# A change to a kernel

A Trainium2 kernel in Tile. Each change is traced through the code before it is run; then its result is given, and at the end why.

## The inputs

From the reference program:

~~~python
kernel_name = 'mk_decoder_postln_d2_seqx_r4_9e67c5'
~~~

The reference program's inputs, by name, type and shape:

~~~text
x: float32 [16, 128, 256]
ctx_1024: float32 [16, 128, 256]
fside_BxSxS2_0: float32 [16, 128, 128]
mask_SxS2_ik0: int32 [128, 128]
L0_attn_gate_norm_w: float32 [256]
L0_attn_gate_w: float32 [8, 256]
L0_attn_shared_gate_w: float32 [1024, 256]
L0_attn_shared_down_w: float32 [256, 512]
L0_attn_expert_gate_w: float32 [8, 1024, 256]
L0_attn_expert_down_w: float32 [8, 256, 512]
L0_xattn_Wq: float32 [256, 256]
L0_xattn_bq: float32 [256]
L0_xattn_Wk: float32 [256, 256]
L0_xattn_bk: float32 [256]
L0_xattn_Wv: float32 [256, 256]
L0_xattn_bv: float32 [256]
L0_xattn_Wo: float32 [256, 256]
L0_xattn_bo: float32 [256]
L0_xattn_distance_scaling: float32 []
L0_ffn_kernel: float32 [256, 256]
L0_ffn_bias: float32 [256]
L0_ffn_a: float32 [256, 16]
L0_ffn_b: float32 [16, 256]
L1_attn_norm_w: float32 [256]
L1_attn_in_proj_w: float32 [256, 1288]
L1_attn_conv_w: float32 [768, 4]
L1_attn_conv_b: float32 [768]
L1_attn_dt_bias: float32 [8]
L1_attn_A_log: float32 [8]
L1_attn_D: float32 [8]
L1_attn_ssm_norm_w: float32 [512]
L1_attn_out_proj_w: float32 [512, 256]
L1_attn_scorer_w1: float32 [256, 64]
L1_attn_scorer_w2: float32 [64, 1]
L1_attn_summ_w: float32 [256, 64]
L1_attn_q_w: float32 [256, 64]
L1_attn_k_w: float32 [64, 64]
L1_attn_v_w: float32 [64, 256]
L1_attn_gate_w: float32 [512, 256]
L1_xattn_W_q: float32 [256, 1024]
L1_xattn_W_k: float32 [256, 1024]
L1_xattn_W_v: float32 [256, 1024]
L1_xattn_W_o: float32 [1024, 256]
L1_ffn_gate_w: float32 [8, 256]
L1_ffn_w_gate: float32 [8, 1024, 256]
L1_ffn_w_up: float32 [8, 1024, 256]
L1_ffn_w_down: float32 [8, 256, 1024]
~~~

## The kernel

This version passes the check below. Parts that the changes do not touch are left out, as marked.

~~~python
from contextlib import ExitStack
from types import SimpleNamespace
import concourse.bass as bass
import concourse.tile as tile
from concourse import mybir
from concourse.masks import make_identity
F32 = mybir.dt.float32
F16 = mybir.dt.float16
BF16 = mybir.dt.bfloat16
I32 = mybir.dt.int32
U32 = mybir.dt.uint32
AF = mybir.ActivationFunctionType
# ... lines 13 to 17 left out
NB = 16
# ... lines 19 to 50 left out
    def new(self, pool, shape, dtype, tag, bufs=None):
        return pool.tile(shape, dtype, name=tag, tag=tag, bufs=bufs)
# ... lines 53 to 75 left out
    def transposed(self, ps, dst, tiles, tag, scale=None):
# ... lines 77 to 86 left out
NE = 8
# ... lines 88 to 92 left out
def stage0(K, early, ahead, late, late_dram, context):
    tc, nc = K.tc, K.nc
    x = K.x
    with ExitStack() as ctx:
        wp = ctx.enter_context(tc.tile_pool(name="s0_w", bufs=3))
        keep = ctx.enter_context(tc.tile_pool(name="s0_keep", bufs=1))
        work = ctx.enter_context(tc.tile_pool(name="s0_work", bufs=2))
        small = ctx.enter_context(tc.tile_pool(name="s0_small", bufs=4))
        dram = ctx.enter_context(tc.tile_pool(name="s0_dram", bufs=1, space=DRAM))
        ps = ctx.enter_context(tc.tile_pool(name="s0_ps", bufs=2, space=PSUM))
        ctx.enter_context(tc.manual_schedule())
        raw, made, held = {}, {}, {}
# ... lines 105 to 110 left out
        halves = [(what, i) for what in "kv" for i in range(2)]
# ... lines 112 to 124 left out
        xT = []
        for g in range(4):
            t = K.new(wp, [P, KD, 4 * P], F32, "q", bufs=5)
            nc.sync.dma_start(t, K.ins["xT"].rearrange("(k p) n -> p k n", p=P)[:, :, 4 * g * P:4 * (g + 1) * P])
            xT.append(t)
# ... lines 130 to 150 left out
        at = K.new(keep, [P, NE], F32, "at")
# ... lines 152 to 167 left out
        def weights(e):
# ... lines 169 to 175 left out
            back = K.new(small, [P, 2], F32, "w_back", bufs=10)
            made[e] = (q[0], q[1][:, 0, :].rearrange("p (k n) -> p k n", n=D), back)
# ... lines 178 to 190 left out
            def means():
                nc.vector.tensor_tensor(back, held[e], parts, ALU.mult)
                nc.vector.tensor_scalar(back, back, 1e-5, None, ALU.max)
                nc.vector.reciprocal(s, back)
# ... lines 195 to 230 left out
        def logits(g):
# ... lines 232 to 235 left out
            for k in range(KD):
                nc.tensor.matmul(
                    held["lgT"][32 * g:32 * g + 32, :], gwp[:, k, :], xT[g][:, k, :], start=(k == 0), stop=(k == KD - 1),
# ... lines 239 to 354 left out
        groups, tiles = [], []
# ... lines 356 to 405 left out
        pg, py, sg, h, pt, hT, po = {}, {}, {}, {}, {}, {}, {}
# ... lines 407 to 443 left out
        def turn(n):
            pt[n] = K.new(ps, [P, 4, P], F32, "ps_t")
            for k in range(4):
                nc.tensor.transpose(pt[n][:, k, :], h[n][:, k * P:(k + 1) * P], K.ident)
# ... lines 448 to 477 left out
        def out_of(bank, to, on_vector):
            t = K.new(work, [P, 512], F32, "kv", bufs=3)
# ... lines 480 to 559 left out
        for n in range(2, 9):
            job(n, next, route, None)
# ... lines 562 to 569 left out
        for n in range(N + 3):
# ... lines 571 to 588 left out
            if 0 < n <= N:
                turn(n - 1)
# ... lines 591 to 600 left out
            for f, args in jobs.get(n, ()):
# ... lines 602 to 609 left out
            if n >= 4:
                for tag in ("ps_k", "ps_g") if n + 2 >= N else ("ps_k",):
                    held["tag"] = tag
                    b = next(made_banks, None)
# ... lines 614 to 617 left out
        assert next(made_banks, None) is None
# ... lines 619 to 652 left out
        K.load(pool, n, [P, KD, D], rearr="(k p) n -> p k n", p=P)
# ... lines 654 to 656 left out
        K.load(pool, n, [P, KD], rearr="(k p) -> p k", p=P) for n in ("l0x_bq", "l0x_bk", "l0x_bv")
# ... lines 658 to 662 left out
def stage1(K, w, w2, ctxT, room, after_experts):
    tc, nc = K.tc, K.nc
    x = K.x
    with ExitStack() as ctx:
        keep = ctx.enter_context(tc.tile_pool(name="s1_keep", bufs=1))
        grp = ctx.enter_context(tc.tile_pool(name="s1_grp", bufs=2))
        work = ctx.enter_context(tc.tile_pool(name="s1_work", bufs=2))
        small = ctx.enter_context(tc.tile_pool(name="s1_small", bufs=4))
        ps = ctx.enter_context(tc.tile_pool(name="s1_ps", bufs=4, space=PSUM))
# ... lines 672 to 703 left out
        nc.vector.tensor_reduce(am, w2.kernel, AX.XY, ALU.max, apply_absolute_value=True)
# ... lines 705 to 712 left out
        s, pss, m, pt, ts, qT, xT = {}, {}, {}, {}, {}, {}, {}
        t, tT, pd, ri, po, oT, py, r, mv, rs, yT = ({} for _ in range(11))
# ... lines 715 to 730 left out
        def turn(g):
            xT[g] = K.new(grp, [P, KD, 512], F32, "xT")
            for k in range(KD):
                px = K.new(ps, [P, 512], F32, "ps_m")
                for i in range(4):
                    nc.tensor.transpose(px[:, i * P:(i + 1) * P], x[4 * g + i][:, k * P:(k + 1) * P], K.ident)
                yield px, xT[g][:, k, :], None
        def queries(g, c):
# ... lines 739 to 741 left out
            for k in range(KD):
                nc.tensor.matmul(pq, w.q[:, k, c * P:(c + 1) * P], xT[g][:, k, :], start=(k == 0), stop=(k == 1))
# ... lines 744 to 893 left out
        out_of(list(turn(0)))
        values(2)
        for c in range(KD):
            out_of(queries(0, c))
# ... lines 898 to 902 left out
        for n in range(NB + 4):
# ... lines 904 to 940 left out
            if prev:
                exp(n - 1, 1, range(6, 8))
                sums = added(n - 1)
                next(sums)
# ... lines 945 to 961 left out
            if prev:
                next(sums)
                next(sums)
                next(sums, None)
# ... lines 966 to 975 left out
            if g < 3 and i == 1:
                banks = list(turn(g + 1))
            elif g < 3 and i > 1:
                banks = list(queries(g + 1, i - 2))
# ... lines 980 to 1002 left out
    w.kernel = K.load(pool, "l0f_kernel", [P, KD, D], rearr="(k p) n -> p k n", p=P)
# ... lines 1004 to 1007 left out
SH = 8
# ... lines 1009 to 1014 left out
SLOTS = 50
# ... lines 1016 to 1055 left out
def ssm(K, w, m):
    tc, nc = K.tc, K.nc
    x = K.x
    with ExitStack() as ctx:
        grp = ctx.enter_context(tc.tile_pool(name="s3_grp", bufs=2))
        work = ctx.enter_context(tc.tile_pool(name="s3_work", bufs=2))
        small = ctx.enter_context(tc.tile_pool(name="s3_small", bufs=2))
        ps = ctx.enter_context(tc.tile_pool(name="s3_ps", bufs=2, space=PSUM))
# ... lines 1064 to 1099 left out
        W = [P, NB, SH]
        dt = K.new(grp, W, F32, "dt", bufs=1)
        da = K.new(grp, W, F32, "da", bufs=1)
        def steps():
# ... lines 1104 to 1117 left out
            v = K.new(small, W, F32, "v", bufs=1)
# ... lines 1119 to 1123 left out
            e = K.new(small, W, F32, "e", bufs=1)
            nc.scalar.activation(e, v, AF.Abs)
            nc.scalar.activation(e, e, AF.Exp, scale=-1.0)
            u = K.new(small, W, F32, "u", bufs=1)
            nc.vector.tensor_scalar(u, e, 1.0, None, ALU.add)
            lost = K.new(small, W, F32, "lost", bufs=1)
# ... lines 1130 to 1136 left out
            nc.vector.tensor_tensor(da, dt, w.a.unsqueeze(1).to_broadcast(W), ALU.mult)
# ... lines 1138 to 1229 left out
        def ranked(g):
            mine = slice(4 * g, 4 * g + 4)
            W = [P, 4, P]
            diag = K.new(work, W, F32, "acc")
            nc.vector.tensor_tensor(
                diag, K.ident.unsqueeze(1).to_broadcast(W), m.score[:, mine].unsqueeze(2).to_broadcast(W), ALU.mult,
            )
            prow = K.new(ps, W, F32, "ps_m", bufs=3)
# ... lines 1238 to 1244 left out
        def counted(g):
            mine = slice(4 * g, 4 * g + 4)
            W = [P, 4, P]
# ... lines 1248 to 1251 left out
            nc.vector.tensor_tensor(
                own, m.row[:, mine, :], m.key[:, mine].unsqueeze(2).to_broadcast(W), ALU.is_equal,
            )
            nc.vector.tensor_tensor(own, own, K.lower.unsqueeze(1).to_broadcast(W), ALU.mult)
# ... lines 1256 to 1278 left out
        for n in range(NB + 3):
# ... lines 1280 to 1301 left out
            if n > 2 and (n - 3) % 4 == 3:
                ranked((n - 3) // 4)
                for k in {6: (0,), 10: (1,), 18: (2, 3)}.get(n, ()):
                    counted(k)
def memory(K, w, m, kv):
    tc, nc = K.tc, K.nc
    x = K.x
    with ExitStack() as ctx:
        one = ctx.enter_context(tc.tile_pool(name="s3m_one", bufs=1, side="right"))
        work = ctx.enter_context(tc.tile_pool(name="s3m_work", bufs=2, side="right"))
        small = ctx.enter_context(tc.tile_pool(name="s3m_small", bufs=4, side="right"))
        ps = ctx.enter_context(tc.tile_pool(name="s3m_ps", bufs=2, space=PSUM))
        ctx.enter_context(tc.manual_schedule(engines={mybir.EngineType.PE}))
        parts = kv.parts(kv.ahead)
        def meanwhile(n):
            for _ in range(n):
                next(parts, None)
# ... lines 1319 to 1326 left out
        W = [P, NB // 2, SLOTS]
        for i in range(2):
            mine = slice(i * NB // 2, (i + 1) * NB // 2)
            ph = pick[:, mine, :]
            nc.vector.tensor_tensor(
                ph, iota.unsqueeze(1).to_broadcast(W), rank[:, mine].unsqueeze(2).to_broadcast(W), ALU.is_equal,
            )
            nc.vector.tensor_tensor(ph, ph, valid[:, mine].unsqueeze(2).to_broadcast(W), ALU.mult)
# ... lines 1335 to 1347 left out
        nc.tensor.matmul(ptot, K.ones, sums, start=True, stop=True)
# ... lines 1349 to 1352 left out
        some = K.new(small, [P, 1], F32, "some")
        nc.vector.tensor_scalar(some, count, 0.0, 0.5, ALU.is_gt, ALU.mult)
        nc.vector.tensor_tensor(cond, cond, some, ALU.mult)
# ... lines 1356 to 1363 left out
        H = [P, 8, SLOTS]
        for i in range(2):
            ph = prob[:, 8 * i:8 * i + 8, :]
            pl = K.new(ps, H, F32, "ps_m")
# ... lines 1368 to 1370 left out
            nc.vector.tensor_tensor(ph, pl, off.unsqueeze(1).to_broadcast(H), ALU.add)
            t = K.new(small, [P, 8], F32, "sm")
            nc.vector.tensor_reduce(t, ph, AX.X, ALU.max)
            nc.vector.tensor_tensor(ph, ph, t.unsqueeze(2).to_broadcast(H), ALU.subtract)
# ... lines 1375 to 1378 left out
            nc.vector.tensor_tensor(ph, ph, t.unsqueeze(2).to_broadcast(H), ALU.mult)
# ... lines 1380 to 1409 left out
        kv.rest = parts
# ... lines 1411 to 1430 left out
class Early4:
    def __init__(self, K, pool):
        self.K = K
        self.k, self.v = (
            {i: K.new(pool, [P, 4 * 2 * P], F32, f"{t}{i}") for i in range(2 * Context4.ahead, NB)} for t in "kv"
        )
    def banks(self, what, half, w, ctxT, new):
        nc, G = self.K.nc, Context4.G
        for g in range(Context4.ahead, NB // G):
            for i in range(2):
                b = G * g + i
                bank = new()
                if what == "k":
                    to = self.k[2 * g + half][:, 512 * i:512 * i + 512]
                    for j in range(2):
                        at = slice((2 * i + j) * P, (2 * i + j + 1) * P)
                        for k in range(KD):
                            nc.tensor.matmul(
                                bank[:, 2 * P * j:2 * P * (j + 1)], w[:, k, at], ctxT[:, k, G * g * P:G * (g + 1) * P],
# ... lines 1450 to 1458 left out
class Context4:
    G = 2
    ahead = 3
    def __init__(self, K, w, ctxT, ring, ps, early):
        self.K, self.w, self.ctxT, self.ring, self.ps, self.early = K, w, ctxT, ring, ps, early
# ... lines 1464 to 1472 left out
    def project(self, dst, wt, src, scale):
        K, nc = self.K, self.K.nc
        for c in range(0, NC, 2):
            pq = K.new(self.ps, [P, 2, self.G * P], F32, "ps_m")
# ... lines 1477 to 1486 left out
    def keys(self, g):
        n = self.G * P
# ... lines 1489 to 1491 left out
        K, nc = self.K, self.K.nc
# ... lines 1493 to 1503 left out
    def parts(self, pairs):
        for g in range(pairs):
            yield from self.keys(g)
            for i in range(self.G):
                yield from self.values(self.G * g + i)
def all_of(parts):
    for _ in parts:
        pass
def stage4(K, w, kv, r5, res):
    tc, nc = K.tc, K.nc
    x = K.x
    with ExitStack() as ctx:
        keep = ctx.enter_context(tc.tile_pool(name="s4_keep", bufs=1))
        grp = ctx.enter_context(tc.tile_pool(name="s4_grp", bufs=2))
        work = ctx.enter_context(tc.tile_pool(name="s4_work", bufs=2))
        small = ctx.enter_context(tc.tile_pool(name="s4_small", bufs=4))
        ps = ctx.enter_context(tc.tile_pool(name="s4_ps", bufs=2, space=PSUM))
# ... lines 1521 to 1524 left out
        G = kv.G
        xT, qT, s, m, t, pt, po, oT, py, r, mv, rs = ({} for _ in range(12))
        kT, v = kv.kT, kv.v
        def turn(g):
            xT[g] = K.new(grp, [P, KD, G * P], F32, "xT", bufs=1)
            px = K.new(kv.ps, [P, KD, G * P], F32, "ps_m")
            for k in range(KD):
                for i in range(G):
                    nc.tensor.transpose(px[:, k, i * P:(i + 1) * P], x[G * g + i][:, k * P:(k + 1) * P], K.ident)
            nc.scalar.copy(xT[g], px)
        def queries(g):
            qT[g] = [K.new(grp, [P, 4, 2 * P], F32, f"qT{j}") for j in range(2)]
            yield from kv.project(qT[g], w.q, xT[g], HK ** -0.5)
        def half(b, j):
            return s[b][:, 8 * j:8 * j + 8, :]
        def scores(b, j):
            g, at = divmod(b, G)
            mine = slice(at * P, at * P + P)
            if j == 0:
                s[b] = K.new(work, [P, NH, P], F32, "s")
            pss = K.new(ps, [P, 2, 4, P], F32, "ps_s")
            for c in range(4):
                for i in range(2):
                    rows = slice(64 * i, 64 * i + 64)
                    nc.tensor.matmul(
                        pss[:, i, c, :], qT[g][j][rows, c, mine], kT[g][j][rows, c, mine], start=True, stop=True,
                    )
            nc.vector.tensor_tensor(
                half(b, j), pss.rearrange("p r c k -> p (r c) k"), hide.unsqueeze(1).to_broadcast([P, 8, P]), ALU.add,
            )
            m[j] = K.new(small, [P, 8], F32, f"m{j}", bufs=2)
            nc.vector.tensor_reduce(m[j], half(b, j), AX.X, ALU.max, negate=True)
            t[j] = K.new(small, [P, 8], F32, f"t{j}", bufs=2)
        def exp(b, j, which):
            for i in which:
                at = half(b, j)[:, i, :]
                nc.scalar.activation(at, at, AF.Exp, bias=m[j][:, i:i + 1], accum_out=t[j][:, i:i + 1])
        def weighted(b, j):
            nc.vector.reciprocal(t[j], t[j])
            nc.gpsimd.tensor_tensor(half(b, j), half(b, j), t[j].unsqueeze(2).to_broadcast([P, 8, P]), ALU.mult)
        def turn_weights(b, i):
            pt[i] = K.new(ps, [P, 4, P], F32, "ps_t")
            for j in range(4):
                nc.tensor.transpose(pt[i][:, j, :], s[b][:, 4 * i + j, :], K.ident)
        def turned(b, i):
            (nc.vector.tensor_copy if i % 2 else nc.scalar.copy)(s[b][:, 4 * i:4 * i + 4, :], pt[i])
        def attend4(b, j):
            if j == 0:
                oT[b] = K.new(work, [P, NC, P], F32, "oT")
            po[j] = K.new(ps, [P, 4, P], F32, "ps_t")
            for c in range(4):
                for i in range(2):
                    nc.tensor.matmul(
                        po[j][64 * i:64 * i + 64, c, :], v[b][:, 2 * (4 * j + c) + i, :], s[b][:, 8 * j + 4 * i + c, :],
                        start=True, stop=True,
                    )
            nc.scalar.copy(oT[b][:, 4 * j:4 * j + 4, :], po[j])
        def product(b):
            py[b] = K.new(kv.ps, [P, D], F32, "ps_m")
            for c in range(NC):
                nc.tensor.matmul(py[b], oT[b][:, c, :], w.o[c // 4][:, c % 4, :], start=(c == 0), stop=(c == NC - 1))
        def residual(b):
            r[b] = K.new(work, [P, D], F32, "r")
            nc.vector.tensor_tensor(r[b], x[b], py[b], ALU.add)
            st = K.new(small, [P, 6], F32, "ln_st")
            nc.vector.bn_stats(st, r[b])
            mv[b] = K.new(small, [P, 2], F32, "ln_mv")
            nc.vector.bn_aggr(mv[b], st)
            rs[b] = K.new(small, [P, 1], F32, "ln_rs")
            K.rsqrt(small, rs[b], mv[b][:, 1:2], 1.0, 1e-5, "ln_t")
        def normed(b):
            nc.vector.tensor_scalar(x[b], r[b], mv[b][:, 0:1], rs[b], ALU.subtract, ALU.mult)
        asked = {}
        def some(held, at, make, n):
            if at not in held:
                held[at] = make(at)
            for _ in range(n):
                next(held[at])
                yield
        def fillers(n):
            if n < 2:
                for _ in range((3, 100)[n]):
# ... lines 1607 to 1615 stand in the diff
            if i == 0:
                hid.append(K.new(work, [P, NH, P], F32, "s").rearrange("p (c t) q -> p c (t q)", t=2))
            pss = K.new(ps, [P, 2, 2, H * TOK], F32, "ps_s")
            res.hidden(
                first, 0, range(2 * i, 2 * i + 2), slice(0, H * TOK), pss[:, 0], pss[:, 1], hid[0][:, 2 * i:2 * i + 2, :],
            )
        def first_down(g):
            pss = K.new(ps, [P, 2, 4, P], F32, "ps_s").rearrange("p i c q -> p (i c q)")
            y = K.new(work, [P, D], F32, "y5")
            res.down(first, 0, g, pss[:, :D], y, lambda c: hid[0][:, c, g * P:(g + 1) * P])
        hid = []
        turn(0)
        for _ in queries(0):
            pass
        turn(1)
        for n in range(NB):
            old, last = n > 0, n > 1
            g, i = divmod(n, G)
            parts = fillers(n)
            scores(n, 0)
            exp(n, 0, range(8))
# ... lines 1637 to 1653 stand in the diff
                turn_weights(n - 1, 0)
                turned(n - 1, 0)
            next(parts, None)
            if n in (11, 12):
                next(early)
            exp(n, 1, range(3, 6))
            if old:
                turn_weights(n - 1, 1)
# ... lines 1662 to 1667 stand in the diff
            exp(n, 1, range(6, 8))
            if old:
                turn_weights(n - 1, 2)
                turned(n - 1, 2)
            next(parts, None)
            if old:
# ... lines 1674 to 1679 stand in the diff
            all_of(parts)
            if old:
                attend4(n - 1, 1)
            if n == 12:
                next(early)
            if i == 1 and g + kv.ahead < NB // G:
                kv.fetch_keys(g + kv.ahead)
            if old and n - 1 + G * kv.ahead < NB:
                kv.fetch_values(n - 1 + G * kv.ahead)
            if n == 13:
                first = load5(
                    K, 0, lambda i, shape: K.new(kv.ring, [P, 4, 2 * P], F32, "ring").rearrange("p c n -> p (c n)")
                    if len(shape) == 2 else K.new(kv.ring, [P, 4, 2 * P], F32, "ring"),
                )
        b = NB - 1
        turn_weights(b, 0)
        turned(b, 0)
        product(b - 1)
        residual(b - 1)
        turn_weights(b, 1)
        turned(b, 1)
        r5.turn(b - 2, small, kv.ps)
        turn_weights(b, 2)
        turned(b, 2)
        normed(b - 1)
        first_hidden(0)
        turn_weights(b, 3)
        turned(b, 3)
        r5.gauge(b - 2, kv.ps)
        attend4(b, 0)
        r5.turn(b - 1, small, kv.ps)
        attend4(b, 1)
        first_hidden(1)
        product(b)
        residual(b)
        first_hidden(2)
        normed(b)
        r5.turn(b, small, kv.ps)
        r5.gauge(b - 1, kv.ps)
        r5.gauge(b, kv.ps)
        next(late)
        next(late)
        first_hidden(3)
        for _ in range(5):
            next(late)
        first_down(0)
# ... lines 1726 to 1732 stand in the diff
def load5(K, e, tile):
    w = SimpleNamespace()
    w.gate, w.up, w.down = [], [], []
    for i, (n, dst) in enumerate((("l1f_gateT", w.gate), ("l1f_upT", w.up))):
        for k in range(KD):
            t = tile(2 * i + k, [P, FI])
            K.nc.sync.dma_start(t, K.ins[n][e][k * P:(k + 1) * P, :])
            dst.append(t)
    for i in range(2):
        t = tile(4 + i, [P, 4, D])
        K.nc.sync.dma_start(t, K.ins["l1f_downT"][e].rearrange("(k p) n -> p k n", p=P)[:, 4 * i:4 * i + 4, :])
        w.down.append(t)
    return w
class Routes:
    def __init__(self, K, pool):
        self.K = K
        self.gw = K.load(pool, "l1f_gate_wT", [P, KD, NE], rearr="(k p) e -> p k e", p=P)
# ... lines 1750 to 1756 stand in the diff
        for k in range(KD):
            nc.tensor.transpose(pt[:, k, :], K.x[b][:, k * P:(k + 1) * P], K.ident)
        self.xT[b] = K.new(work, [P, KD, P], F32, "xT5", bufs=2)
        nc.scalar.copy(self.xT[b], pt)
    def gauge(self, b, ps):
        K, nc = self.K, self.K.nc
        pa = K.new(ps, [P, NE], F32, "ps_m")
        for k in range(KD):
            nc.tensor.matmul(pa, self.xT[b][:, k, :], self.gw[:, k, :], start=(k == 0), stop=(k == KD - 1))
        nc.vector.tensor_copy(self.aff[:, b, :], pa)
    def choose(self, a, e, work, ps):
        K, nc = self.K, self.K.nc
        n = (e - a) * NE
        aff = self.aff[:, a:e, :]
        W = [P, e - a, NE]
        t = K.new(work, W[:2], F32, f"sm{a}", bufs=2)
        nc.vector.tensor_reduce(t, aff, AX.X, ALU.max)
        nc.vector.tensor_tensor(aff, aff, t.unsqueeze(2).to_broadcast(W), ALU.subtract)
        nc.scalar.activation(aff, aff, AF.Exp)
        yield
        t = K.new(work, W[:2], F32, f"sm{a}", bufs=2)
        nc.vector.tensor_reduce(t, aff, AX.X, ALU.add)
        nc.vector.reciprocal(t, t)
        nc.vector.tensor_tensor(aff, aff, t.unsqueeze(2).to_broadcast(W), ALU.mult)
        yield
        pt = K.new(ps, [n, P], F32, "ps_m")
        nc.tensor.transpose(pt, aff.rearrange("p b e -> p (b e)"), K.ident)
        left = K.new(work, [P, P], F32, "left5", bufs=1)[:n]
        nc.vector.tensor_copy(left, pt)
        for _ in range(TOK // 8):
            yield
            best = K.new(work, [P, 8], F32, "best5", bufs=2)[:n]
            nc.vector.max(best, left)
            nc.vector.match_replace(left, best, left, -1.0)
        sel = K.new(work, [P, P], F32, "sel5", bufs=1)[:n]
        nc.vector.tensor_scalar(sel, left, 0.0, None, ALU.is_lt)
        nc.vector.tensor_tensor_scan(left, K.ones[:n, :], sel, 0.0, ALU.mult, ALU.add)
        nc.vector.tensor_tensor(left, left, sel, ALU.mult)
        nc.vector.tensor_scalar(left, left, 1.0, None, ALU.subtract)
        yield
        pt = K.new(ps, [P, n], F32, "ps_m")
        nc.tensor.transpose(pt, left, K.ident[:n, :n])
# ... lines 1799 to 1813 stand in the diff
        nc.scalar.copy(self.xin[:, :, :, b * TOK:(b + 1) * TOK], pg)
    def ways(self, g, work, ps, ring):
        K, nc = self.K, self.K.nc
        back = K.new(ring, [P, 4, 2 * P], F32, "half", bufs=4).rearrange("p i (j t) -> p i j t", j=2)
        self.back.append(back)
        for i in range(0, 4, 2):
            pb = K.new(ps, [P, 2, 2, P], F32, "ps_m")
            for j in range(2):
                b = 4 * g + i + j
                gated = K.new(work, [P, NE, TOK], F32, "gated", bufs=2)
                nc.gpsimd.tensor_tensor(
                    gated, self.hot(b, work), self.aff[:, b, :].unsqueeze(2).to_broadcast([P, NE, TOK]), ALU.mult,
                )
                for k in range(2):
                    nc.tensor.transpose(
                        pb[:, j, k, :], gated[:, 4 * k:4 * k + 4, :].rearrange("p e t -> p (e t)"), K.ident,
                    )
            nc.vector.tensor_copy(back[:, i:i + 2, :, :], pb)
class Results:
    def __init__(self, K, r, ring):
        self.K, self.r, self.ring = K, r, ring
    def hidden(self, w, e, chunks, cols, pg, pu, h):
        nc = self.K.nc
        for m, ps in ((w.gate, pg), (w.up, pu)):
            for j, c in enumerate(chunks):
                for k in range(KD):
                    nc.tensor.matmul(
                        ps[:, j, :], m[k][:, c * P:(c + 1) * P], self.r.xin[:, k, e, cols],
                        start=(k == 0), stop=(k == KD - 1),
                    )
        nc.scalar.activation(h, pg, AF.Silu)
        nc.vector.tensor_tensor(h, h, pu, ALU.mult)
    def down(self, w, e, g, pd, y, rows):
        K, nc = self.K, self.K.nc
        for c in range(FI // P):
            nc.tensor.matmul(pd, rows(c), w.down[c // 4][:, c % 4, :], start=(c == 0), stop=(c == FI // P - 1))
        nc.scalar.copy(y, pd)
        if e % 4 == 0:
            if g == 0:
                self.y = []
            self.y.append(K.new(self.ring, [P, 4, D], F32, "ring"))
        at = slice(e % 4 * TOK, e % 4 * TOK + TOK)
        for i in range(4):
            nc.sync.dma_start(self.y[g][at, i, :], y[i * TOK:i * TOK + TOK, :])
def stage5(K, r, res, wp, first, out, ring):
    tc, nc = K.tc, K.nc
    x = K.x
    with ExitStack() as ctx:
        work = ctx.enter_context(tc.tile_pool(name="s5_work", bufs=2))
        small = ctx.enter_context(tc.tile_pool(name="s5_small", bufs=4))
        ps = ctx.enter_context(tc.tile_pool(name="s5_ps", bufs=2, space=PSUM))
        def tile_of(i, shape):
            return K.new(wp, shape, F32, f"w5_{i}")
        weights = [first, load5(K, 1, tile_of)]
        for e in range(NE):
            w = weights[e]
            hid = []
            n = 2 if e == 0 else 1
            wide = NB * TOK // n
            for c in range(0, FI // P, n):
                pg, pu = (K.new(ps, [P, n, wide], F32, t) for t in ("ps_g", "ps_m"))
                h = K.new(work, [P, n, wide], F32, "h", bufs=12)
                res.hidden(w, e, range(c, c + n), slice(NB * TOK - wide, NB * TOK), pg, pu, h)
                hid += [h[:, j, :] for j in range(n)]
            if e + 2 < NE:
                weights.append(load5(K, e + 2, tile_of))
            for g in range(4 - 4 // n, 4):
                y = K.new(work, [P, D], F32, "y", bufs=4)
                at = (g - 4 + 4 // n) * P
                res.down(w, e, g, K.new(ps, [P, D], F32, "ps_y"), y, lambda c: hid[c][:, at:at + P])
            if e == 0:
                for g in range(4):
                    r.ways(g, small, ps, ring)
            if e % 4 < 3:
                continue
            for b in range(NB):
                g, i = divmod(b, 4)
                po = K.new(ps, [P, D], F32, "ps_o")
                nc.tensor.matmul(po, r.back[g][:, i, e // 4, :], res.y[g][:, i, :], start=True, stop=True)
                nc.vector.tensor_tensor(x[b], x[b], po, ALU.add)
# ... lines 1894 to 1897 left out
def decoder(tc, ins, out):
    with ExitStack() as ctx:
        K = Kernel(tc, ins, ctx)
        def pool(stack, name, **kw):
            return stack.enter_context(tc.tile_pool(name=name, **{"bufs": 1, **kw}))
        with ExitStack() as until4:
# ... lines 1904 to 1926 left out
            def between():
# ... lines 1928 to 1930 left out
                w.kv = Context4(K, w.four, w.ctxT, ring, ps, context)
                return w.kv
            with until3:
                stage3(K, w.three, between)
            r5 = Routes(K, pool(ctx, "routes"))
            res = Results(K, r5, w.kv.ring)
            first = stage4(K, w.four, w.kv, r5, res)
        p5 = pool(ctx, "w_5", bufs=2)
        stage5(K, r5, res, p5, first, out, w.kv.ring)
def layout(inputs):
# ... lines 1941 to 1945 left out
    a = {
        "x": i["x"],
        "xT": T(i["x"].reshape(tokens, D)),
# ... lines 1949 to 1991 left out
~~~

## The check

Each version is built for the chip and then run in the instruction-level simulator with its race detector on. The run must end, and the outputs must be finite and agree with the reference within bounds. A version can fail by a data race, a semaphore race, a deadlock, NaN or inf, wrong values, a read of memory that it has not written, or a refusal by the build. The simulator fills memory that was never written with NaN and refuses most reads of bytes that still belong to an earlier tile. Tile gives a tile its slot at its first write; tiles of one tag take their slots in the order in which the code first writes them, while other ready work may be reordered; a deadlock over slots is found when the kernel is built. The race detector takes semaphore waits and drains, with what follows from them, as order. Queue order serves between TensorE's matmuls and transposes, except in the row-tile case below; on another engine it does not order a compute instruction's write after an earlier compute instruction's read, whatever the distance. It also counts as data races, when nothing orders them, two engines on one PSUM bank and 32-partition quadrant, reads included; two matmuls from different row tiles of one tiling mode into one bank and quadrant; and two Pool instructions in which different Q7 cores both read or both write the same 16 partitions, the cores being counted from each operand's start partition. A wait on an engine's compute instruction covers its earlier compute instructions. Most reads of SBUF or PSUM bytes last written under another tensor's name are refused, padding included.

## Change 1, to the kernel above

~~~diff
--- before.py
+++ after.py
@@ -1607,9 +1607,10 @@
                     if next(kv.rest, kv) is kv:
                         break
                     yield
-            for b in {13: (0, 1), 14: (2, 3, 4, 5), 15: (6, 7)}.get(n, ()):
+            for b in taken.get(n, ()):
                 r5.take(b, small, kv.ps)
                 yield
+        taken = {13: (0, 1), 14: (2, 3, 4, 5), 15: (6, 7)}
         H = NB // 2
         early, late = r5.choose(0, H, small, kv.ps), r5.choose(H, NB, small, kv.ps)
         def first_hidden(i):
@@ -1637,17 +1638,20 @@
             if last:
                 product(n - 2)
                 residual(n - 2)
+            if n > 13:
+                for b in taken[n]:
+                    r5.want(b, small)
             scores(n, 1)
-            if g + 1 < NB // G:
-                all_of(some(asked, g + 1, queries, 2))
+            more = some(asked, g + 1, queries, 2) if g + 1 < NB // G else iter(())
             if last:
                 normed(n - 2)
             if n > 2:
                 r5.turn(n - 3, small, kv.ps)
-            if i == 1 and g + 2 < NB // G:
-                turn(g + 2)
             if n in (11, 12, 13):
                 next(early, None)
+            if n == 13:
+                for b in taken[n]:
+                    r5.want(b, small)
             weighted(n, 0)
             exp(n, 1, range(0, 3))
             if old:
@@ -1662,6 +1666,7 @@
                 turned(n - 1, 1)
             if n > 2:
                 r5.gauge(n - 3, kv.ps)
+            next(more, None)
             next(parts, None)
             if n in (11, 12):
                 next(early)
@@ -1674,6 +1679,9 @@
                 turn_weights(n - 1, 3)
                 turned(n - 1, 3)
             weighted(n, 1)
+            all_of(more)
+            if i == 1 and g + 2 < NB // G:
+                turn(g + 2)
             next(parts, None)
             if old:
                 attend4(n - 1, 0)
@@ -1726,7 +1734,10 @@
         first_down(1)
         all_of(late)
         for b in range(H, NB):
-            r5.take(b, small, kv.ps)
+            r5.want(b, small)
+            if b > H:
+                r5.take(b - 1, small, kv.ps)
+        r5.take(NB - 1, small, kv.ps)
     return first
 TOK = 32
 FI = 1024
@@ -1750,7 +1761,7 @@
         self.aff = K.new(pool, [P, NB, NE], F32, "aff")
         self.pos = K.new(pool, [P, NB, NE], F32, "pos")
         self.xin = K.new(pool, [P, KD, NE, NB * TOK], F32, "xin")
-        self.xT, self.back = {}, []
+        self.xT, self.back, self.hots = {}, [], {}
     def turn(self, b, work, ps):
         K, nc = self.K, self.K.nc
         pt = K.new(ps, [P, KD, P], F32, "ps_m")
@@ -1799,15 +1810,17 @@
         nc.vector.tensor_copy(self.pos[:, a:e, :].rearrange("p b e -> p (b e)"), pt)
     def hot(self, b, pool):
         K, W = self.K, [P, NE, TOK]
-        hot = K.new(pool, W, F32, "hot", bufs=2)
+        hot = K.new(pool, W, F32, "hot", bufs=4)
         K.nc.vector.tensor_tensor(
             hot, K.iota[:, :TOK].unsqueeze(1).to_broadcast(W), self.pos[:, b, :].unsqueeze(2).to_broadcast(W),
             ALU.is_equal,
         )
         return hot
+    def want(self, b, work):
+        self.hots[b] = self.hot(b, work)
     def take(self, b, work, ps):
         K, nc = self.K, self.K.nc
-        hot = self.hot(b, work)
+        hot = self.hots.pop(b)
         pg = K.new(ps, [P, KD, NE, TOK], F32, "ps_m")
         for k in range(KD):
             nc.tensor.matmul(pg[:, k, :, :], K.x[b][:, k * P:(k + 1) * P], hot, start=True, stop=True)
~~~

### Trace

1. The diff, hunk by hunk.
 - `fillers`: the block list becomes a name, `taken = {13: (0, 1), 14: (2, 3, 4, 5), 15: (6, 7)}`, bound after the def.
 - Loop head: `r5.want(b, small)` for n > 13 before `scores(n, 1)` and for n == 13 after `next(early, None)`. The two query pieces become a generator `more`. `turn(g + 2)` leaves this place (tags "xT" bufs=1, "ps_m").
 - After `gauge`: `next(more, None)`, which emits query piece one.
 - After `weighted(n, 1)`: `all_of(more)`, then `turn(g + 2)`.
 - Tail: want/take pipelined one block apart for b = 8..15.
 - `Routes`: new dict `hots`; tag "hot" goes from 2 to 4 slots of [P, 8, 32] F32 (1 KiB each); `take` pops the tile instead of making it.

2. Is `taken` bound when used? `fillers` is a generator function inside `stage4`, first called in the loop over n. The assignment runs before `turn(0)`. `taken[n]` for n = 14 and 15 and for n == 13 all exist. The closure resolves at call time, so this is sound.

3. Is `pos` written before `want` reads it? `hot` reads `self.pos[:, b, :]`, which `choose` writes only after its last yield. Yields in `choose`: one after Exp, one after the multiply, TOK // 8 = 4 in the loop, one after the subtract. That is 7, so the eighth `next` emits the transpose back and `tensor_copy(self.pos...)`.
 - Calls at n = 11: `next(early, None)`, the `next(early)` after the first `next(parts, None)`, and the one in the third hunk's context: 3.
 - n = 12: the same 3 plus `if n == 12: next(early)`: 4, total 7.
 - n = 13: `next(early, None)` is the eighth.
 The new wants for blocks 0 and 1 stand directly after that eighth call. Placed one line earlier they would have read unwritten `pos`; here the written order is right, and Tile gives the read-after-write on Vector its wait. For n = 14 and 15, blocks 2..7 lie in the same written half.

4. Does each `take` find its key? n = 13: `parts` is first advanced after `turned(n - 1, 0)`, later than the wants. It takes 0, then 1, with the rest drained by `all_of(parts)`. n = 14: wants 2, 3, 4, 5 before `scores(14, 1)`; the takes come at three `next(parts, None)` and `all_of`. n = 15: 6 and 7 likewise. No KeyError arises.

5. Slots of "hot", 4 of them. Wants 0, 1 fill slots 0 and 1; both are read by matmuls emitted within n = 13. Wants 2, 3 use slots 2 and 3. Wants 4, 5 reuse slots 0 and 1, whose readers `take(0)`, `take(1)` come earlier in the code. At n = 14 four tiles are live, exactly four slots. At n = 15 all four readers have been emitted, and 6 and 7 take slots 2 and 3. Could a want sit ahead of the reader it needs? Only with a fifth live tile, and none exists.

6. Tail: want 8; want 9, take 8; want 10, take 9; ...; want 15, take 14; then `r5.take(NB - 1, ...)` takes 15. With `b > H` and H = 8, each key 8..15 is popped once. At most two are live. `all_of(late)` precedes the loop, so `pos[8:16]` has been written. `K.x[b]` for 15 was normed well before.

7. `more`: are the same query pieces still emitted before they are needed? `some` makes `queries(g + 1)` lazily and does 2 nexts per n. In `project` the range(0, NC, 2) has 4 trips (NC = 8, since `attend4` covers two lots of four chunks). For n = 2g, 2 pieces; for n = 2g + 1, 2 more. New: `next(more, None)` runs piece one and stops at the yield; `all_of(more)` runs piece two and finishes. The count stays 2 per n, so `scores(2g + 2, 0)` still finds all of `qT[g + 1]`. Lines 1477 to 1486 of `project` are left out; the number of `next` calls on the inner generator has not changed. At n = 14, 15, `iter(())` gives None and nothing.

8. "xT" has one slot: does the moved `turn` overwrite inputs of later queries? n = 1: query pieces 3 and 4 of group 1 read `xT[1]`, the last inside `all_of(more)`; then `turn(2)` writes the slot. n = 2: pieces 1 and 2 of group 2 read `xT[2]`. Middle trip n = 7: pieces of group 4 finish, then `turn(5)`. Last: n = 11, g = 5, group 6 finishes, then `turn(7)`, read at n = 12 and 13. Had `turn` stayed put with `more` deferred, the slot would have been wanted before its old readers; moving it after `all_of(more)` closes that. `turn(g + 2)` reads x[2g + 4] and x[2g + 5], while `normed` has reached only n - 2, so these are still the old rows.

9. "qT0"/"qT1" have two slots each. `qT[g + 1]` replaces `qT[g - 1]`, last read in `scores(2g - 1, 1)`, a whole block earlier. Held up by nothing.

10. PSUM. `px` in `turn` is 2 x 256 x 4 = 2 KiB, one bank; `pg` in `take` is 2 x 8 x 32 x 4 = 2 KiB. Each "ps_m" tile in `turn`, `take`, `gauge` and `product` is fully written and then evacuated within its function or in the `residual` that follows directly, so new neighbours do not leave one open while another is asked for. The score matmuls on rows 0-63 and 64-127 write `pss[:, i]`, 2 KiB apart, hence separate banks in "ps_s"; the relocated query matmuls use "ps_m". No different-row-tile pair in one bank is introduced.

11. At n = 0 and 1, `kv.rest` pieces interleave differently with query pieces. They use `ctxT`, ring tiles and "ps_m"; the printed lines show no use of "xT" by them. The inner lines of `keys` and `values` are left out.

12. Operands and space. `want` is the same Vector `is_equal` on SBUF as before; `take` feeds it to TensorE from SBUF. `ways` in stage5 still calls `hot`, now with 4 slots. Growth is 2 KiB per partition in `s4_small` and in `s5_small`; ring and context pool sizes are left out, so no total can be formed.

13. Weighing. The riskiest new access is the read of `pos` by wants 0 and 1 at n = 13, closed by the eighth `next(early, None)` just above; next is the single "xT" slot, closed by `all_of(more)` before `turn(g + 2)`. What remains is the unseen space total and the unseen body of `project`. The forecast is that the version passes.

Verdict before the run: it passes the check (chance of passing: 92 in 100).

### Result

The version passed the check. It also gave the right result on a Trainium2 chip.

## Why change 1 passed

A near version deadlocked:

~~~text
DeadlockException: Deadlock detected!
Tile ps_m_7627 (needed by I-7628, InstMatmult from kernel.py::1480) is waiting for a slot of tag 'ps_m' (without tag= or offset=, a tile's tag is its name) of pool 'kv_ps' (bufs=2); all of that tag's slots are held by ps_m_7596, ps_m_7614.
Tile xT_7595 (needed by I-7601, InstTensorCopy from kernel.py::1534) is waiting for a slot of tag 'xT' (without tag= or offset=, a tile's tag is its name) of pool 's4_grp' (bufs=1); all of that tag's slots are held by xT_7477.
If the tiles on a line above must be live at the same time, raise bufs= for their tag or give some of them another tag.
  line 1997, in kernel: with tile.TileContext(nc) as tc:
~~~

From that version to this one:

~~~diff
--- before.py
+++ after.py
@@ -1639,6 +1639,7 @@
                 product(n - 2)
                 residual(n - 2)
-            for b in taken.get(n, ()):
-                r5.want(b, small)
+            if n > 13:
+                for b in taken[n]:
+                    r5.want(b, small)
             scores(n, 1)
             more = some(asked, g + 1, queries, 2) if g + 1 < NB // G else iter(())
@@ -1647,8 +1648,9 @@
             if n > 2:
                 r5.turn(n - 3, small, kv.ps)
-            if i == 1 and g + 2 < NB // G:
-                turn(g + 2)
             if n in (11, 12, 13):
                 next(early, None)
+            if n == 13:
+                for b in taken[n]:
+                    r5.want(b, small)
             weighted(n, 0)
             exp(n, 1, range(0, 3))
@@ -1679,4 +1681,6 @@
             weighted(n, 1)
             all_of(more)
+            if i == 1 and g + 2 < NB // G:
+                turn(g + 2)
             next(parts, None)
             if old:
~~~

The place most easily broken is `turn(g + 2)`. Its "xT" tag has `bufs=1`, and its `px` keeps a "ps_m" slot until `nc.scalar.copy(xT[g], px)` runs. In this version `all_of(more)` stands before `turn(g + 2)`. Every query matmul that reads the old xT is then already written, none waits behind `px`, and the slot can pass on.

The near version had `turn(g + 2)` ahead of the deferred query pieces. Its message fits: xT_7595, needed by the copy I-7601, waits for xT_7477. I-7628, a matmul from `kernel.py::1480` and likely a query matmul in `project`, waits for a "ps_m" slot. Likely ps_m_7596 is `px`, stuck until the copy. The old xT is freed only by the query reads, which need that PSUM. Which tile ps_m_7614 is, the message does not say. The numbers fit a `kv.rest` piece at n = 1, taken by the first `next(parts, None)` after `turn(2)`; `gauge` does not run there, since it needs n > 2. The two hunks that move `turn` remove this cycle.

The rule comes from code and message: where `manual_schedule` fixes the written order and `bufs=` is not raised, a one-slot tile must have its last reader written before code that holds another scarce slot while waiting for it, if those reads' own matmuls also need that scarce slot and no other slot of its tag can come free.

The second risk is `pos`. The eighth `next(early, None)` at n = 13 writes it, and `r5.want` for blocks 0 and 1 stands just below. A want placed above that call was not run to a result, since the build stopped first.

The trace in hindsight. The forecast was right. Step 8 decided it: it named the slot conflict that an undeferred `turn` would meet, and closed it with `all_of(more)`. It did not trace the PSUM half of the cycle, the `px` held in "ps_m". Step 3's count of 3 + 4 calls and the eighth at n = 13 recounts correctly.

Step 4 is false: "the takes come at three `next(parts, None)` and `all_of`". The loop has four `next(parts, None)` before `all_of(parts)`, so at n = 14 each does one take; nothing depended on it.

The pass settles the open space total in step 12 and the unseen body of `project` in step 7. Step 11 rested on the left-out lines of `keys` and `values`.

To carry over. When reads of a `bufs=1` tile are deferred, check that the function refilling that tile is written after the last deferred read, above all if it holds a PSUM slot that those reads' own matmuls also need.
